# Attention phase: software pipeline carried across loop trips with a peeled last trip, and max-search work interleaved differently on TensorE and VectorE

A Trainium2 kernel in raw Bass, reviewed for correctness before it was run.

## The reference

~~~python
import numpy as np
import jax
import jax.numpy as jnp
def _softmax(x, axis=-1):
    return jax.nn.softmax(x, axis=axis)
def _gelu(x):
    return jax.nn.gelu(x, approximate=True)
def _silu(x):
    return jax.nn.silu(x)
def _sigmoid(x):
    return jax.nn.sigmoid(x)
def _layernorm(x, axis=-1, eps=1e-05):
    m = jnp.mean(x, axis=axis, keepdims=True)
    v = jnp.var(x, axis=axis, keepdims=True)
    return (x - m) / jnp.sqrt(v + eps)
def _scatter_add(tgt, idx, src, axis=0):
    return tgt.at[idx].add(src)
def _segment_sum(src, seg, n):
    return jax.ops.segment_sum(src, seg, n)
kernel_name = 'mk_prb_d1_jaxref_r4_e6b66f'
def setup_inputs(seed: int=0):
    np.random.seed(seed)
    _w = jnp.asarray
    def _L0_attn_setup():
        import jax, jax.numpy as jnp
        import numpy as np
        N_HEAD = 16
        R = 8
        THRESHOLD = 0.1
        def _causal_attention(Q, K, V):
            D = Q.shape[-1]
            scores = jnp.einsum('bhqd,bhkd->bhqk', Q, K) / jnp.sqrt(jnp.asarray(D, Q.dtype))
            T = Q.shape[2]
            causal = jnp.tril(jnp.ones((T, T), dtype=bool))
            scores = jnp.where(causal, scores, jnp.asarray(-jnp.inf, scores.dtype))
            probs = jax.nn.softmax(scores, axis=-1)
            return jnp.einsum('bhqk,bhkd->bhqd', probs, V)
        key = jax.random.key(seed)
        k1, k2, k3 = jax.random.split(key, 3)
        B, T, C = (2, 512, 512)
        fused_dim = 3 * C
        x = jax.random.normal(k1, (B, T, C), dtype=jnp.float32)
        W_attn = jax.random.normal(k2, (fused_dim, C), dtype=jnp.float32) * (1.0 / np.sqrt(C))
        W_proj = jax.random.normal(k3, (C, C), dtype=jnp.float32) * (1.0 / np.sqrt(C))
        w_std = jnp.ones((N_HEAD,), dtype=jnp.float32) * 0.5
        w_rec = jnp.ones((N_HEAD,), dtype=jnp.float32) * 0.3
        return {'x': x, 'W_attn': W_attn, 'W_proj': W_proj, 'w_std': w_std, 'w_rec': w_rec}
    _L0_attn_in = _L0_attn_setup()
    def _L0_ffn_setup():
        import jax, jax.numpy as jnp
        import numpy as np
        B, S, H, I = (1, 64, 512, 1536)
        def _quantized_matmul(x, w, scale):
            wq = w.astype(jnp.float8_e4m3fn).astype(x.dtype)
            y = jnp.einsum('bsi,io->bso', x, wq)
            return y * scale
        key = jax.random.key(seed)
        ks = jax.random.split(key, 7)
        return {'x': jax.random.normal(ks[0], (B, S, H), dtype=jnp.float32), 'gate_w': jax.random.normal(ks[1], (H, I), dtype=jnp.float32) * 0.02, 'up_w': jax.random.normal(ks[2], (H, I), dtype=jnp.float32) * 0.02, 'down_w': jax.random.normal(ks[3], (I, H), dtype=jnp.float32) * 0.02, 'gate_scale': jax.random.uniform(ks[4], (I,), dtype=jnp.float32, minval=0.5, maxval=1.5), 'up_scale': jax.random.uniform(ks[5], (I,), dtype=jnp.float32, minval=0.5, maxval=1.5), 'down_scale': jax.random.uniform(ks[6], (H,), dtype=jnp.float32, minval=0.5, maxval=1.5)}
    _L0_ffn_in = _L0_ffn_setup()
    _d = {'L0_attn_x': _L0_attn_in['x'], 'L0_attn_W_attn': _L0_attn_in['W_attn'], 'L0_attn_W_proj': _L0_attn_in['W_proj'], 'L0_attn_w_std': _L0_attn_in['w_std'], 'L0_attn_w_rec': _L0_attn_in['w_rec'], 'L0_ffn_gate_w': _L0_ffn_in['gate_w'], 'L0_ffn_up_w': _L0_ffn_in['up_w'], 'L0_ffn_down_w': _L0_ffn_in['down_w'], 'L0_ffn_gate_scale': _L0_ffn_in['gate_scale'], 'L0_ffn_up_scale': _L0_ffn_in['up_scale'], 'L0_ffn_down_scale': _L0_ffn_in['down_scale']}
    _x0 = _d['L0_attn_x']
    _d['L0_attn_x'] = jax.random.normal(jax.random.fold_in(jax.random.key(seed), 1), (1, 4096, 512), dtype=_x0.dtype)
    del _x0
    return _d
def reference(L0_attn_x, L0_attn_W_attn, L0_attn_W_proj, L0_attn_w_std, L0_attn_w_rec, L0_ffn_gate_w, L0_ffn_up_w, L0_ffn_down_w, L0_ffn_gate_scale, L0_ffn_up_scale, L0_ffn_down_scale):
    def _L0_attn_ref(x, W_attn, W_proj, w_std, w_rec):
        import jax, jax.numpy as jnp
        import numpy as np
        N_HEAD = 16
        R = 8
        THRESHOLD = 0.1
        def _causal_attention(Q, K, V):
            D = Q.shape[-1]
            scores = jnp.einsum('bhqd,bhkd->bhqk', Q, K) / jnp.sqrt(jnp.asarray(D, Q.dtype))
            T = Q.shape[2]
            causal = jnp.tril(jnp.ones((T, T), dtype=bool))
            scores = jnp.where(causal, scores, jnp.asarray(-jnp.inf, scores.dtype))
            probs = jax.nn.softmax(scores, axis=-1)
            return jnp.einsum('bhqk,bhkd->bhqd', probs, V)
        B, T, C = x.shape
        H = N_HEAD
        head_dim = C // H
        D_std = head_dim - R
        q_std_end = H * D_std
        k_std_end = q_std_end + H * D_std
        v_end = k_std_end + C
        q_low_end = v_end + H * R
        fused = jnp.einsum('btc,fc->btf', x, W_attn)
        def split_heads(a, d):
            return a.reshape(B, T, H, d).transpose(0, 2, 1, 3)
        Q_std = split_heads(fused[..., :q_std_end], D_std)
        K_std = split_heads(fused[..., q_std_end:k_std_end], D_std)
        V = split_heads(fused[..., k_std_end:v_end], head_dim)
        Q_low = split_heads(fused[..., v_end:q_low_end], R)
        K_low = split_heads(fused[..., q_low_end:], R)
        use_ra = (w_rec > THRESHOLD).reshape(1, H, 1, 1)
        ws = jnp.sqrt(jnp.clip(w_std, 1e-08, None)).reshape(1, H, 1, 1)
        wr = jnp.sqrt(jnp.clip(w_rec, 1e-08, None)).reshape(1, H, 1, 1)
        Qf_low = jnp.where(use_ra, wr * K_low, ws * Q_low)
        Kf_low = jnp.where(use_ra, wr * Q_low, ws * K_low)
        Qf = jnp.concatenate([ws * Q_std, Qf_low], axis=-1)
        Kf = jnp.concatenate([ws * K_std, Kf_low], axis=-1)
        out = _causal_attention(Qf, Kf, V)
        out = out.transpose(0, 2, 1, 3).reshape(B, T, C)
        return jnp.einsum('btc,oc->bto', out, W_proj)
    def _L0_ffn_ref(x, gate_w, up_w, down_w, gate_scale, up_scale, down_scale):
        import jax, jax.numpy as jnp
        import numpy as np
        B, S, H, I = (1, 64, 512, 1536)
        def _quantized_matmul(x, w, scale):
            wq = w.astype(jnp.float8_e4m3fn).astype(x.dtype)
            y = jnp.einsum('bsi,io->bso', x, wq)
            return y * scale
        gate = jax.nn.silu(_quantized_matmul(x, gate_w, gate_scale))
        up = _quantized_matmul(x, up_w, up_scale)
        fuse = gate * up
        return _quantized_matmul(fuse, down_w, down_scale)
    x = L0_attn_x
    xn = _layernorm(x, axis=-1)
    x = x + _L0_attn_ref(xn, L0_attn_W_attn, L0_attn_W_proj, L0_attn_w_std, L0_attn_w_rec) + _L0_ffn_ref(xn, L0_ffn_gate_w, L0_ffn_up_w, L0_ffn_down_w, L0_ffn_gate_scale, L0_ffn_up_scale, L0_ffn_down_scale)
    return x
_drawn_inputs = setup_inputs
def setup_inputs(seed=0):
    import zlib
    import numpy as np
    out = dict(_drawn_inputs(seed))
    spreads = {'L0_attn_w_std': (0.5, 0.2), 'L0_attn_w_rec': (0.30000001192092896, 0.6)}
    factors = {}
    for name, (base, spread) in spreads.items():
        noise = np.random.default_rng([zlib.crc32(name.encode()), seed]).standard_normal(out[name].shape)
        drawn = base * np.exp(spread * noise) if base else spread * noise
        out[name] = jnp.asarray(drawn.astype(out[name].dtype))
    for name, factor in factors.items():
        out[name] = (out[name] * factor).astype(out[name].dtype)
    return out
~~~

## The kernel before

This version passed the check below.

Parts that the change does not touch are left out, as marked.

~~~python
import math
import concourse.bass as bass
from concourse import mybir
from contextlib import ExitStack
F32 = mybir.dt.float32
F16 = mybir.dt.float16
BF16 = mybir.dt.bfloat16
F8 = mybir.dt.float8e4
ALU = mybir.AluOpType
ACT = mybir.ActivationFunctionType
AX = mybir.AxisListType
P = 128
T = 4096
C = 512
H = 16
D = C // H
R = 8
DS = D - R
I = 1536
CC = C // P
IT = I // P
QT = 512
NT = T // QT
TB = QT // P
NB = T // P
ROWS = 3 * D
THRESHOLD = 0.1
EPS = 1e-5
MASKED = -1e30
LIFT = 18 * math.log(2.0) * math.sqrt(D)
EXP_SCALE = 1.0 / math.sqrt(D)
def setup_phase(nc, a, keep, ph):
    with ExitStack() as ctx:
        sem = lambda name: ctx.enter_context(nc.semaphore(name))
        sb = lambda name, shape, dt: ctx.enter_context(nc.sbuf_tensor(name, shape, dt))
# ... lines 36 to 93 left out
        @block.gpsimd
        def _(pool):
            nc.gpsimd.memset(keep["ident"][:, :], 0.0).then_inc(mask_zero, 1)
            nc.gpsimd.memset(keep["ident16"][:, :], 0.0).then_inc(mask_zero, 1)
            nc.gpsimd.memset(keep["mask_kq"][:, :], 0.0).then_inc(mask_zero, 1)
            nc.gpsimd.memset(keep["mask_qk"][:, :], 0.0).then_inc(mask_zero, 1)
            nc.gpsimd.memset(ph["v_parts"][:, :, :, 3, :], 1.0).then_inc(ones_done, 1)
            pool.wait_ge(mask_zero, 4)
            for m in (keep["ident"], keep["ident16"]):
                nc.gpsimd.affine_select(out=m[:, :], in_=m[:, :], compare_op=ALU.not_equal, fill=1.0,
# ... lines 104 to 111 left out
            for n, (_, c, kind) in enumerate(loads):
                pool.wait_ge(ffn_cast, n + 1)
                nc.gpsimd.tensor_copy(ffn_dst(c, kind), stage8[:, n % 2, :]).then_inc(ffn_wide, 1)
        @block.scalar
        def _(act):
# ... lines 117 to 142 left out
        def _(dve):
# ... lines 144 to 151 left out
            for t in range(NT):
                dve.wait_ge(x_in[t], 16)
                for b in range(t * TB, (t + 1) * TB):
                    nc.vector.bn_stats(stats[:, b, :], keep["x"][:, b, :]).then_inc(stats_done, 1)
            dve.wait_ge(stats_done, NB)
            for b in range(NB):
# ... lines 158 to 179 left out
            dve.wait_ge(raw_in, 32)
            def spread(row, width):
                return row.unsqueeze(2).broadcast_to([P, H, width])
            for k in (0, 1):
# ... lines 184 to 210 left out
def token_phase(nc, a, keep, ph, scratch):
    with ExitStack() as ctx:
        sem = lambda name: ctx.enter_context(nc.semaphore(name))
        sb = lambda name, shape, dt: ctx.enter_context(nc.sbuf_tensor(name, shape, dt))
# ... lines 215 to 223 left out
        ps = [ctx.enter_context(nc.psum_tensor(f"tok_ps{n}", [P, QT], F32)) for n in range(8)]
# ... lines 225 to 249 left out
        NQK = 2 * CC
        NACC = NQK + 2 * TB
# ... lines 252 to 260 left out
        def _(pe):
            with pe.Fori(0, NT) as t:
                for b in range(TB):
                    pe.wait_ge(xn_ready, t * TB + (b + 1))
                    for c in range(CC):
# ... lines 266 to 270 left out
                        nc.tensor.transpose(bank[:, 0:P], xn[:, b % 2, c * P:(c + 1) * P],
                                            keep["ident"][:, :]).then_inc(turned, 1)
                pe.wait_ge(xt_ready, t * CC * TB + CC * TB)
                pe.wait_ge(xtl_ready, t * CC * TB + CC * TB)
                for n in range(NQK + TB):
# ... lines 276 to 279 left out
                    for c in range(CC):
# ... lines 281 to 284 left out
                        else:
                            b = n - NQK
                            mm = nc.tensor.matmul(acc[n % 2][:, :], xt[:, c, b * P:(b + 1) * P],
                                                  w_v[:, c, :], start=(c == 0), stop=(c == CC - 1))
                    mm.then_inc(acc_ready, 1)
                for i in range(IT):
                    for k in (0, 1):
# ... lines 292 to 296 left out
                        for c in range(CC):
                            for part in (0, 1):
                                mm = nc.tensor.matmul(gu[k][i % 2][:, :],
# ... lines 300 to 302 left out
                                                      stop=(c == CC - 1 and part == 1))
                        mm.then_inc(gate_ready if k == 0 else up_ready, 1)
                pe.wait_ge(fuse_mid, t * IT + IT)
                pe.wait_ge(fuse_low, t * IT + IT)
                for b in range(TB):
# ... lines 308 to 311 left out
                    for i in range(IT):
                        for part in range(3):
                            mm = nc.tensor.matmul(acc[b % 2][:, :],
# ... lines 315 to 317 left out
                                                  stop=(i == IT - 1 and part == 2))
                    mm.then_inc(acc_ready, 1)
        @block.scalar
        def _(act):
            with act.Fori(0, NT) as t:
                for n in range(CC * TB):
                    b, c = n // CC, n % CC
                    act.wait_ge(turned, t * CC * TB + (n + 1))
                    nc.scalar.activation(xt[:, c, b * P:(b + 1) * P], turn[n % 2][:, 0:P], ACT.Copy)
                    nc.scalar.activation(xt_part[:, 0, c, b * P:(b + 1) * P], turn[n % 2][:, 0:P],
                                         ACT.Copy).then_inc(xt_ready, 1)
                for n in range(NQK):
                    act.wait_ge(acc_ready, t * NACC + (n + 1))
                    act.wait_ge(qk_saved[n % 2], (t * (NQK // 2) + (n // 2 + 1)) * 32)
                    nc.scalar.activation(qk_part[:, n % 2, 0, :], acc[n % 2][:, :], ACT.Copy)\
                        .then_inc(high_ready, 1)
                for b in range(TB):
                    act.wait_ge(acc_ready, t * NACC + (NQK + b + 1))
                    act.wait_ge(v_saved[b % 2], (t * (TB // 2) + (b // 2 + 1)) * 16)
                    nc.scalar.activation(v_parts[:, b % 2, :, 0, :],
                                         acc[b % 2][:, :].rearrange("p (h d) -> p h d", h=H),
                                         ACT.Copy).then_inc(high_ready, 1)
                    act.wait_ge(low_ready, t * (NQK + TB) + (NQK + b + 1))
                    nc.scalar.activation(v_parts[:, b % 2, :, 1, :],
                                         v_rest[:, b % 2, :].rearrange("p (h d) -> p h d", h=H),
                                         ACT.Copy).then_inc(v_mid, 1)
                for i in range(IT + 2):
                    if i < IT:
# ... lines 346 to 348 left out
                        nc.scalar.activation(gate[:, i % 2, :], gu[0][i % 2][:, :], ACT.Silu,
                                             scale=ph["gu_scale"][:, 0, i:i + 1])\
                            .then_inc(silu_ready, 1)
                    if 1 <= i <= IT:
                        act.wait_ge(fuse_ready, t * IT + i)
                        nc.scalar.activation(fuse_part[:, 0, i - 1, :], fuse[:, (i - 1) % 2, :],
                                             ACT.Copy).then_inc(fuse_high, 1)
                    if i >= 2:
                        act.wait_ge(fuse_rem, t * IT + (i - 1))
                        nc.scalar.activation(fuse_part[:, 1, i - 2, :], fuse_rest[:, i % 2, :],
                                             ACT.Copy).then_inc(fuse_mid, 1)
                act.wait_ge(acc_ready, t * NACC + NACC)
        @block.gpsimd
        def _(pool):
            with pool.Fori(0, NT) as t:
                for i in range(IT + 1):
                    if i < IT:
                        pool.wait_ge(fuse_high, t * IT + (i + 1))
                        if i >= 2:
                            pool.wait_ge(fuse_mid, t * IT + (i - 1))
                            pool.wait_ge(fuse_low, t * IT + (i - 1))
                        nc.gpsimd.tensor_tensor(fuse_rest[:, i % 2, :], fuse[:, i % 2, :],
                                                fuse_part[:, 0, i, :], ALU.subtract)\
                            .then_inc(fuse_rem, 1)
                    if i >= 1:
                        pool.wait_ge(fuse_mid, t * IT + i)
                        nc.gpsimd.tensor_tensor(fuse_part[:, 2, i - 1, :], fuse_rest[:, (i - 1) % 2, :],
                                                fuse_part[:, 1, i - 1, :], ALU.subtract)\
                            .then_inc(fuse_low, 1)
        @block.vector
        def _(dve):
            dve.sem_inc(down_scaled, 2)
            with dve.Fori(0, NT) as t:
                for b in range(TB):
                    if b >= 2:
                        dve.wait_ge(turned, t * CC * TB + CC * (b - 1))
                    nc.vector.tensor_scalar(xn[:, b % 2, :], keep["x"][:, bass.ds(t * TB + b, 1), :]
                                            .rearrange("p b c -> p (b c)"),
                                            ph["mean"][:, bass.ds(t * TB + b, 1)],
                                            ph["rstd"][:, bass.ds(t * TB + b, 1)],
                                            ALU.subtract, ALU.mult).then_inc(xn_ready, 1)
                    if b >= 1:
                        low_parts(dve, t, b - 1)
                low_parts(dve, t, TB - 1)
                for n in range(NQK):
                    dve.wait_ge(high_ready, t * (NQK + TB) + (n + 1))
                    nc.vector.tensor_tensor(qk_part[:, n % 2, 1, :], acc[n % 2][:, :],
                                            qk_part[:, n % 2, 0, :], ALU.subtract)\
                        .then_inc(low_ready, 1)
                for b in range(TB):
# ... lines 399 to 401 left out
                    nc.vector.tensor_tensor(v_rest[:, b % 2, :].rearrange("p (h d) -> p h d", h=H),
                                            acc[b % 2][:, :].rearrange("p (h d) -> p h d", h=H),
                                            v_parts[:, b % 2, :, 0, :], ALU.subtract)\
                        .then_inc(low_ready, 1)
                    dve.wait_ge(v_mid, t * TB + (b + 1))
                    nc.vector.tensor_tensor(v_parts[:, b % 2, :, 2, :],
                                            v_rest[:, b % 2, :].rearrange("p (h d) -> p h d", h=H),
                                            v_parts[:, b % 2, :, 1, :], ALU.subtract)\
                        .then_inc(v_low, 1)
                for i in range(IT):
# ... lines 412 to 419 left out
                for b in range(TB):
# ... lines 421 to 425 left out
                    dve.wait_ge(down_scaled, t * TB + (b + 1 + 2))
                    xb = keep["x"][:, bass.ds(t * TB + b, 1), :].rearrange("p b c -> p (b c)")
                    nc.vector.tensor_tensor(xb, xb, ffn_out[:, b % 2, :], ALU.add)\
                        .then_inc(down_added, 1)
        @block.sync
        def _(sp):
            for k in (0, 1):
                sp.sem_inc(qk_saved[k], 32)
                sp.sem_inc(v_saved[k], 16)
            with sp.Fori(0, NT) as t:
                for n in range(NQK):
                    sp.wait_ge(low_ready, t * (NQK + TB) + (n + 1))
                    for part in (0, 1):
                        sp.dma_start(scratch["qk"][n // CC, part, (n % CC) * P:(n % CC + 1) * P,
                                                   bass.ds(t * QT, QT)],
                                     qk_part[:, n % 2, part, :]).then_inc(qk_saved[n % 2], 16)
                for b in range(TB):
                    sp.wait_ge(v_low, t * TB + (b + 1))
                    sp.dma_start(scratch["v"][bass.ds(t * QT + b * P, P), :, :],
                                 v_parts[:, b % 2, :, :, :].rearrange("p h k d -> p h (k d)"))\
                        .then_inc(v_saved[b % 2], 16)
            for k in (0, 1):
                sp.wait_ge(qk_saved[k], (NT * (NQK // 2) + 1) * 32)
                sp.wait_ge(v_saved[k], (NT * (TB // 2) + 1) * 16)
def score_pairs():
    pairs = []
    for i in range(NT):
        for j in range(0, TB * i, 2):
            pairs.append((i, [(j, 0, 0, QT, False), (j + 1, 0, QT, QT, False)]))
        j = TB * i
        pairs.append((i, [(j, 0, 0, QT, True), (j + 1, P, QT, QT - P, True)]))
        pairs.append((i, [(j + 2, 2 * P, 0, QT - 2 * P, True), (j + 3, 3 * P, 2 * P, QT - 3 * P, True)]))
    return pairs
def max_chunks():
    chunks = []
    for r in range(NB):
        for k in range(0, (r + 1) * P, QT):
            width = min(QT, (r + 1) * P - k)
            chunks.append((r, k, width, k + width == (r + 1) * P))
    return chunks
PAIRS = score_pairs()
CHUNKS = max_chunks()
NPAIR = len(PAIRS)
NCHUNK = len(CHUNKS)
FIRST_SLOT = 4
LAST_SLOT = NPAIR - 4
PV_LAG = 2
OUT_LAG = 1
NP_BUF = 4
SPLIT = 640
def chunks_at(slot):
    span = LAST_SLOT - FIRST_SLOT
    lo, hi = (min(max((s - FIRST_SLOT) * NCHUNK // span, 0), NCHUNK) for s in (slot, slot + 1))
    return range(lo, hi)
def attention_phase(nc, keep, scratch):
    with ExitStack() as ctx:
        sem = lambda name: ctx.enter_context(nc.semaphore(name))
        sb = lambda name, shape, dt: ctx.enter_context(nc.sbuf_tensor(name, shape, dt))
        q_sb = [sb(f"q_sb{k}", [P, T], F16) for k in (0, 1)]
        k_sb = [sb(f"k_sb{k}", [P, T], F16) for k in (0, 1)]
        v_sb = [sb(f"v_sb{k}", [P, NB, P], BF16) for k in (0, 1)]
        probs = sb("probs", [P, NP_BUF, 2 * QT], F32)
        probs_low = sb("probs_low", [P, NP_BUF, 2 * QT], F16)
        out_sb = sb("out_sb", [P, 2, QT], F32)
        row_max = sb("row_max", [P, NB, NT], F32)
        head_max = sb("head_max", [P, NB], F32)
        shift = sb("shift", [NB, P], F16)
        scores = [ctx.enter_context(nc.psum_tensor(f"scores{n}", [P, 2 * QT], F32)) for n in (0, 1)]
        search = [ctx.enter_context(nc.psum_tensor(f"search{n}", [P, QT], F32)) for n in (0, 1)]
        out_ps = [ctx.enter_context(nc.psum_tensor(f"out_ps{n}", [P, QT], F32)) for n in (0, 1)]
        probs_high = probs[:, :, :].rearrange("p b q -> p (b q)").bitcast(BF16)\
            .rearrange("p (b q two) -> p b q two", b=NP_BUF, two=2)
        filled = sem("filled")
        qk_loaded = [sem("qk_loaded0"), sem("qk_loaded1")]
        v_loaded = [sem("v_loaded0"), sem("v_loaded1")]
        shift_loaded = [sem("shift_loaded0"), sem("shift_loaded1")]
        scores_ready = sem("scores_ready")
        exp_done = sem("exp_done")
        low_pool = sem("low_pool")
        low_dve = sem("low_dve")
        pv_done = sem("pv_done")
        out_copied = sem("out_copied")
        out_saved = [sem("out_saved0"), sem("out_saved1")]
        search_ready = sem("search_ready")
        search_used = sem("search_used")
# ... lines 511 to 513 left out
        block = ctx.enter_context(nc.Block())
        def pe_search(pe, base, b, c):
            r, k, width, diag = CHUNKS[c]
            bank = search[c % 2]
            if c == 0:
                pe.wait_ge(qk_loaded[b], base["loads"][b])
                if base is not first:
                    pe.wait_ge(shift_ready, base["head"])
            if c >= 2:
                pe.wait_ge(search_used, base["chunk"] + (c - 1))
            mm = nc.tensor.matmul(bank[:, 0:width], q_sb[b][0:ROWS, r * P:(r + 1) * P],
                                  k_sb[b][0:ROWS, k:k + width], start=True, stop=not diag)
            if diag:
                mm = nc.tensor.matmul(bank[:, width - P:width], keep["ident16"][:, :],
                                      keep["mask_qk"][:, :], start=False, stop=True)
            mm.then_inc(search_ready, 1)
        def dve_search(dve, base, c):
            r, k, width, _ = CHUNKS[c]
            dve.wait_ge(search_ready, base["chunk"] + (c + 1))
            nc.vector.reduce_max(row_max[:, r, k // QT:k // QT + 1], search[c % 2][:, 0:width], AX.X)\
                .then_inc(search_used, 1)
        def dve_max(dve, base):
            dve.wait_ge(search_used, base["chunk"] + NCHUNK)
            nc.vector.reduce_max(head_max[:, :], row_max[:, :, :], AX.X).then_inc(max_ready, 1)
        def pe_turn(pe, base):
            pe.wait_ge(max_ready, base["head"] + 1)
            nc.tensor.transpose(search[0][0:NB, 0:P], head_max[:, :], keep["ident"][:, :])\
                .then_inc(max_turned, 1)
        def dve_shift(dve, base, b):
            dve.wait_ge(max_turned, base["head"] + 1)
            dve.wait_ge(shift_loaded[1 - b], base["shifts"][1 - b])
            nc.vector.tensor_scalar(shift[:, :], search[0][0:NB, 0:P], -1.0, LIFT, ALU.mult, ALU.add)\
                .then_inc(shift_ready, 1)
        def sp_shift(sp, base, b):
            sp.wait_ge(shift_ready, base["head"] + 1)
            sp.dma_start(q_sb[b][ROWS:ROWS + 1, :],
                         shift[:, :]).then_inc(shift_loaded[b], 16)
        def sp_load(sp, head, b):
            rows = bass.ds(head * D, D)
            for at, part in ((0, 0), (1, 0), (2, 1)):
                sp.dma_start(q_sb[b][at * D:(at + 1) * D, :], scratch["qk"][0, part, rows, :])\
                    .then_inc(qk_loaded[b], 16)
            for at, part in ((0, 0), (1, 1), (2, 0)):
                sp.dma_start(k_sb[b][at * D:(at + 1) * D, :], scratch["qk"][1, part, rows, :])\
                    .then_inc(qk_loaded[b], 16)
            sp.dma_start(v_sb[b][:, :, :], scratch["v"].rearrange("(n p) h m -> p n h m", p=P)
                         [:, :, bass.ds(head, 1), :].rearrange("p n h m -> p n (h m)"))\
                .then_inc(v_loaded[b], 16)
        def search_base(it, s):
            b = 1 - s
            return {"chunk": it * (2 * NCHUNK) + (s + 1) * NCHUNK, "head": it * 2 + (s + 1),
                    "loads": {b: (it + (1 if s == 0 else 2)) * 96},
                    "shifts": {s: (it + 1) * 16}}
        first = {"chunk": 0, "head": 0, "loads": {0: 96}, "shifts": {1: 0}}
        @block.gpsimd
        def _(pool):
            for b in (0, 1):
                nc.gpsimd.memset(k_sb[b][ROWS:ROWS + 1, :], 1.0).then_inc(filled, 1)
                pool.wait_ge(filled, b + 1)
            nc.gpsimd.memset(row_max[:, :, :], MASKED).then_inc(filled, 1)
            with pool.Fori(0, H // 2) as it:
                for s in (0, 1):
                    for k in range(NPAIR):
                        n = s * NPAIR + k
                        pool.wait_ge(exp_done, it * (2 * NPAIR) + (n + 1))
                        pool.wait_ge(pv_done, it * (2 * NPAIR) + (n + 1))
                        width = min(SPLIT, sum(st[3] for st in PAIRS[k][1]))
                        nc.gpsimd.tensor_tensor(probs_low[:, n % NP_BUF, 0:width],
                                                probs[:, n % NP_BUF, 0:width],
                                                probs_high[:, n % NP_BUF, 0:width, 1],
                                                ALU.subtract).then_inc(low_pool, 1)
        @block.tensor
        def _(pe):
            pe.sem_inc(pv_done, NP_BUF)
            pe.wait_ge(filled, 3)
            for c in range(NCHUNK):
                pe_search(pe, first, 0, c)
            pe_turn(pe, first)
            with pe.Fori(0, H // 2) as it:
                def score_pair(n):
                    s, k = divmod(n, NPAIR)
                    if k == 0:
                        pe.wait_ge(shift_loaded[s], (it + 1) * 16)
                    if n >= 2:
                        pe.wait_ge(exp_done, it * (2 * NPAIR) + (n - 1))
                    i, steps = PAIRS[k]
                    for j, q0, col, width, diag in steps:
                        out = scores[n % 2][:, col:col + width]
                        mm = nc.tensor.matmul(out, k_sb[s][0:ROWS + 1, j * P:(j + 1) * P],
                                              q_sb[s][0:ROWS + 1, i * QT + q0:(i + 1) * QT],
                                              start=True, stop=not diag)
                        if diag:
                            mm = nc.tensor.matmul(out[:, 0:P], keep["ident16"][:, :],
                                                  keep["mask_kq"][:, :], start=False, stop=True)
                    mm.then_inc(scores_ready, 1)
                def product_pair(n):
                    s, k = divmod(n, NPAIR)
                    i, steps = PAIRS[k]
                    tile = s * NT + i
                    if k == 0:
                        pe.wait_ge(v_loaded[s], (it + 1) * 16)
                    if steps[0][0] == 0:
                        pe.wait_ge(out_copied, it * (2 * NT) + (tile + 1))
                    pe.wait_ge(low_pool, it * (2 * NPAIR) + (n + 1))
                    if sum(st[3] for st in steps) > SPLIT:
                        pe.wait_ge(low_dve, it * (2 * NDVE) + (dve_before(n) + 1))
                    for j, q0, col, width, _ in steps:
                        for part in (0, 1):
                            rhs = (probs_high[:, n % NP_BUF, col:col + width, 1] if part == 0
                                   else probs_low[:, n % NP_BUF, col:col + width])
                            mm = nc.tensor.matmul(out_ps[tile % 2][:, q0:QT], v_sb[s][:, j, :], rhs,
                                                  start=(j == 0 and part == 0),
                                                  stop=(j == TB * (i + 1) - 1 and part == 1))
                    mm.then_inc(pv_done, 1)
                score_pair(0)
                for n in range(2 * NPAIR + PV_LAG):
                    if n + 1 < 2 * NPAIR:
                        score_pair(n + 1)
                    if n < 2 * NPAIR:
                        s, k = divmod(n, NPAIR)
                        base = search_base(it, s)
                        for c in chunks_at(k):
                            pe_search(pe, base, 1 - s, c)
                        if k == LAST_SLOT:
                            pe_turn(pe, base)
                    if n >= PV_LAG:
                        product_pair(n - PV_LAG)
        @block.vector
        def _(dve):
            dve.wait_ge(filled, 3)
            for c in range(NCHUNK):
                dve_search(dve, first, c)
            dve_max(dve, first)
            dve.wait_ge(max_turned, 1)
            nc.vector.tensor_scalar(shift[:, :], search[0][0:NB, 0:P], -1.0, LIFT, ALU.mult, ALU.add)\
                .then_inc(shift_ready, 1)
            with dve.Fori(0, H // 2) as it:
                for n in range(2 * NPAIR):
                    s, k = divmod(n, NPAIR)
                    base = search_base(it, s)
                    for c in chunks_at(k):
                        dve_search(dve, base, c)
                    if k == LAST_SLOT - 1:
                        dve_max(dve, base)
                    if k == LAST_SLOT + 1:
                        dve_shift(dve, base, 1 - s)
                    total = sum(st[3] for st in PAIRS[k][1])
                    if total > SPLIT:
                        dve.wait_ge(exp_done, it * (2 * NPAIR) + (n + 1))
                        dve.wait_ge(pv_done, it * (2 * NPAIR) + (n + 1))
                        nc.vector.tensor_tensor(probs_low[:, n % NP_BUF, SPLIT:total],
                                                probs[:, n % NP_BUF, SPLIT:total],
                                                probs_high[:, n % NP_BUF, SPLIT:total, 1],
                                                ALU.subtract).then_inc(low_dve, 1)
        @block.scalar
        def _(act):
            act.sem_inc(out_copied, 2)
            with act.Fori(0, H // 2) as it:
                for n in range(2 * NPAIR + PV_LAG + OUT_LAG):
                    if n < 2 * NPAIR:
                        s, k = divmod(n, NPAIR)
                        width = sum(st[3] for st in PAIRS[k][1])
                        act.wait_ge(scores_ready, it * (2 * NPAIR) + (n + 1))
                        act.wait_ge(pv_done, it * (2 * NPAIR) + (n + 1))
                        nc.scalar.activation(probs[:, n % NP_BUF, 0:width], scores[n % 2][:, 0:width],
                                             ACT.Exp, scale=EXP_SCALE).then_inc(exp_done, 1)
                    m = n - PV_LAG - OUT_LAG
                    if m >= 0 and (m % NPAIR == NPAIR - 1 or PAIRS[m % NPAIR][0] != PAIRS[m % NPAIR + 1][0]):
                        tile = (m // NPAIR) * NT + PAIRS[m % NPAIR][0]
                        act.wait_ge(pv_done, it * (2 * NPAIR) + (m + 1 + NP_BUF))
                        act.wait_ge(out_saved[tile % 2], it * (NT * 16) + (tile // 2 + 1) * 16)
                        nc.scalar.activation(out_sb[:, tile % 2, :], out_ps[tile % 2][:, :], ACT.Copy)\
                            .then_inc(out_copied, 1)
        @block.sync
        def _(sp):
            for b in (0, 1):
                sp.sem_inc(out_saved[b], 16)
            sp_load(sp, 0, 0)
            sp_shift(sp, first, 0)
            with sp.Fori(0, H // 2) as it:
                for s in (0, 1):
                    sp.wait_ge(pv_done, it * (2 * NPAIR) + (s * NPAIR + NP_BUF))
                    sp_load(sp, it * 2 + 1 if s == 0 else (it * 2 + 2) % H, 1 - s)
                    for i in range(NT):
                        tile = s * NT + i
                        if i == NT - 1:
                            sp_shift(sp, search_base(it, s), 1 - s)
                        sp.wait_ge(out_copied, it * (2 * NT) + (tile + 1 + 2))
                        sp.dma_start(scratch["out"][:, bass.ds(it * (2 * D) + s * D, D), i * QT:(i + 1) * QT],
                                     out_sb[:, tile % 2, :]).then_inc(out_saved[tile % 2], 16)
            for b in (0, 1):
                sp.wait_ge(out_saved[b], ((H // 2) * NT + 1) * 16)
                sp.wait_ge(v_loaded[b], (H // 2 + 1 - b) * 16)
                sp.wait_ge(shift_loaded[b], (H // 2 + 1 - b) * 16)
def dve_before(n):
    return sum(1 for m in range(n) if sum(st[3] for st in PAIRS[m % NPAIR][1]) > SPLIT)
NDVE = dve_before(NPAIR)
def output_phase(nc, a, keep, scratch, out):
    with ExitStack() as ctx:
        sem = lambda name: ctx.enter_context(nc.semaphore(name))
        sb = lambda name, shape, dt: ctx.enter_context(nc.sbuf_tensor(name, shape, dt))
        w_proj = sb("w_proj", [P, CC, C], F32)
        parts = sb("parts", [P, 2, CC, 4, QT], F32)
        attn = sb("attn", [P, 2, CC, QT], F32)
        ps = [ctx.enter_context(nc.psum_tensor(f"proj_ps{n}", [P, C], F32)) for n in range(4)]
        w_in = sem("w_in")
        parts_in = [sem("parts_in0"), sem("parts_in1")]
        summed = sem("summed")
        attn_step = sem("attn_step")
        proj_ready = sem("proj_ready")
        y_ready = sem("y_ready")
        y_saved = sem("y_saved")
        block = ctx.enter_context(nc.Block())
        def add_tile(dve, t):
            for b in range(t * TB, (t + 1) * TB):
                dve.wait_ge(proj_ready, b + 1)
                nc.vector.tensor_tensor(keep["x"][:, b, :], ps[b % 4][:, :], keep["x"][:, b, :], ALU.add)\
                    .then_inc(y_ready, 1)
        @block.sync
        def _(sp):
            for t in range(NT):
                if t >= 2:
                    sp.wait_ge(attn_step, 3 * (t - 1))
                for c in range(CC):
                    sp.dma_start(parts[:, t % 2, c, :, :],
                                 scratch["out"][:, c * P:(c + 1) * P, t * QT:(t + 1) * QT]
                                 .rearrange("k r q -> r k q")).then_inc(parts_in[t % 2], 16)
        @block.gpsimd
        def _(pool):
            for t in range(NT):
                pool.wait_ge(parts_in[t % 2], 16 * CC * (t // 2 + 1))
                nc.gpsimd.tensor_tensor(parts[:, t % 2, :, 0, :], parts[:, t % 2, :, 0, :],
                                        parts[:, t % 2, :, 1, :], ALU.add).then_inc(summed, 1)
        @block.vector
        def _(dve):
            for t in range(NT):
                dve.wait_ge(parts_in[t % 2], 16 * CC * (t // 2 + 1))
                pt = parts[:, t % 2, :, :, :]
# ... lines 752 to 760 left out
                if t >= 1:
                    add_tile(dve, t - 1)
            add_tile(dve, NT - 1)
        @block.tensor
        def _(pe):
            pe.wait_ge(w_in, 16)
            for t in range(NT):
                pe.wait_ge(attn_step, 3 * (t + 1))
                for b in range(t * TB, (t + 1) * TB):
                    if b >= 4:
                        pe.wait_ge(y_ready, b - 3)
                    for c in range(CC):
                        mm = nc.tensor.matmul(ps[b % 4][:, :],
                                              attn[:, t % 2, c, (b % TB) * P:(b % TB + 1) * P],
                                              w_proj[:, c, :], start=(c == 0), stop=(c == CC - 1))
                    mm.then_inc(proj_ready, 1)
        @block.scalar
        def _(act):
            act.dma_start(w_proj[:, :, :], a["w_proj"].rearrange("(c p) f -> p c f", p=P)).then_inc(w_in, 16)
            for t in range(NT):
                act.wait_ge(y_ready, (t + 1) * TB)
                act.dma_start(out[t * QT:(t + 1) * QT, :].rearrange("(b p) c -> p b c", p=P),
                              keep["x"][:, t * TB:(t + 1) * TB, :]).then_inc(y_saved, 16)
            act.wait_ge(y_saved, 16 * NT)
def build(nc, a, out):
    scratch = {
        "qk": nc.dram_tensor("qk_scratch", (2, 2, C, T), F16).ap(),
        "v": nc.dram_tensor("v_scratch", (T, H, P), BF16).ap(),
        "out": nc.dram_tensor("out_scratch", (4, C, T), F32).ap(),
    }
    with ExitStack() as ctx:
        sb = lambda c, name, shape, dt: c.enter_context(nc.sbuf_tensor(name, shape, dt))
        keep = {
            "x": sb(ctx, "x_sb", [P, NB, C], F32),
            "ident": sb(ctx, "ident", [P, P], F32),
            "ident16": sb(ctx, "ident16", [P, P], BF16),
            "mask_kq": sb(ctx, "mask_kq", [P, P], BF16),
            "mask_qk": sb(ctx, "mask_qk", [P, P], BF16),
        }
        with ExitStack() as early:
            ph = {
                "w_qk": sb(early, "w_qk_sb", [P, 2, CC, C], F32),
# ... lines 803 to 811 left out
            }
            with ExitStack() as st:
                ph["stage"] = sb(st, "stage", [P, 3, I], F32)
                setup_phase(nc, a, keep, ph)
            token_phase(nc, a, keep, ph, scratch)
        attention_phase(nc, keep, scratch)
        output_phase(nc, a, keep, scratch, out)
def kernel(**inputs):
    import numpy as _np
    import concourse.bacc as _bacc
    from concourse import mybir as _mybir
    from concourse.bass_utils import run_bass_kernel_spmd as _run
    arr = {n: _np.asarray(v) for n, v in inputs.items()}
    w = arr["L0_attn_W_attn"]
# ... lines 826 to 842 left out
    data = {n: _np.ascontiguousarray(v) for n, v in data.items()}
    nc = _bacc.Bacc("TRN2", target_bir_lowering=False, num_devices=1)
    args = {n: nc.dram_tensor(f"in_{n}", v.shape, _mybir.dt.from_np(v.dtype), kind="ExternalInput").ap()
            for n, v in data.items()}
    out = nc.dram_tensor("out", (T, C), F32, kind="ExternalOutput").ap()
    build(nc, args, out)
    r = _run(nc, [{f"in_{n}": v for n, v in data.items()}], core_ids=[0])
    return r.results[0]["out"].reshape(1, T, C)
~~~

## The change

The attention loop used to drain its score, exp and product pipeline at the end of every two-head trip. The new version peels a prologue and a last trip, so that each of TensorE and ScalarE runs ahead into the next trip's first pairs. It also drops the wrap-around reload and search after the last head. Max-search matmuls now sit between the two product steps of a slot, VectorE takes the low-part subtraction after one search chunk, and the search ends two slots earlier.

~~~diff
--- before.py
+++ after.py
@@ -465,11 +465,12 @@
     return chunks
 PAIRS = score_pairs()
 CHUNKS = max_chunks()
 NPAIR = len(PAIRS)
+NIT = 2 * NPAIR
 NCHUNK = len(CHUNKS)
 FIRST_SLOT = 4
-LAST_SLOT = NPAIR - 4
+LAST_SLOT = NPAIR - 6
 PV_LAG = 2
 OUT_LAG = 1
 NP_BUF = 4
 SPLIT = 640
@@ -561,84 +562,98 @@
                 .then_inc(v_loaded[b], 16)
         def search_base(it, s):
             b = 1 - s
             return {"chunk": it * (2 * NCHUNK) + (s + 1) * NCHUNK, "head": it * 2 + (s + 1),
-                    "loads": {b: (it + (1 if s == 0 else 2)) * 96},
-                    "shifts": {s: (it + 1) * 16}}
+                    "loads": {b: it * 96 + (1 if s == 0 else 2) * 96},
+                    "shifts": {s: it * 16 + 16}}
         first = {"chunk": 0, "head": 0, "loads": {0: 96}, "shifts": {1: 0}}
         @block.gpsimd
         def _(pool):
             for b in (0, 1):
                 nc.gpsimd.memset(k_sb[b][ROWS:ROWS + 1, :], 1.0).then_inc(filled, 1)
                 pool.wait_ge(filled, b + 1)
             nc.gpsimd.memset(row_max[:, :, :], MASKED).then_inc(filled, 1)
             with pool.Fori(0, H // 2) as it:
-                for s in (0, 1):
-                    for k in range(NPAIR):
-                        n = s * NPAIR + k
-                        pool.wait_ge(exp_done, it * (2 * NPAIR) + (n + 1))
-                        pool.wait_ge(pv_done, it * (2 * NPAIR) + (n + 1))
-                        width = min(SPLIT, sum(st[3] for st in PAIRS[k][1]))
-                        nc.gpsimd.tensor_tensor(probs_low[:, n % NP_BUF, 0:width],
-                                                probs[:, n % NP_BUF, 0:width],
-                                                probs_high[:, n % NP_BUF, 0:width, 1],
-                                                ALU.subtract).then_inc(low_pool, 1)
+                for n in range(NIT):
+                    pool.wait_ge(exp_done, it * NIT + (n + 1))
+                    pool.wait_ge(pv_done, it * NIT + (n + 1))
+                    width = min(SPLIT, width_of(n))
+                    nc.gpsimd.tensor_tensor(probs_low[:, n % NP_BUF, 0:width],
+                                            probs[:, n % NP_BUF, 0:width],
+                                            probs_high[:, n % NP_BUF, 0:width, 1],
+                                            ALU.subtract).then_inc(low_pool, 1)
         @block.tensor
         def _(pe):
             pe.sem_inc(pv_done, NP_BUF)
             pe.wait_ge(filled, 3)
             for c in range(NCHUNK):
                 pe_search(pe, first, 0, c)
             pe_turn(pe, first)
-            with pe.Fori(0, H // 2) as it:
-                def score_pair(n):
-                    s, k = divmod(n, NPAIR)
+            def score_pair(it, n):
+                head, k = divmod(n, NPAIR)
+                s = head % 2
+                if k == 0:
+                    pe.wait_ge(shift_loaded[s], it * 16 + (head // 2 + 1) * 16)
+                if n >= 2 or it is not 0:
+                    pe.wait_ge(exp_done, it * NIT + (n - 1))
+                i, steps = PAIRS[k]
+                for j, q0, col, width, diag in steps:
+                    out = scores[n % 2][:, col:col + width]
+                    mm = nc.tensor.matmul(out, k_sb[s][0:ROWS + 1, j * P:(j + 1) * P],
+                                          q_sb[s][0:ROWS + 1, i * QT + q0:(i + 1) * QT],
+                                          start=True, stop=not diag)
+                    if diag:
+                        mm = nc.tensor.matmul(out[:, 0:P], keep["ident16"][:, :],
+                                              keep["mask_kq"][:, :], start=False, stop=True)
+                mm.then_inc(scores_ready, 1)
+            def product_step(it, n, x):
+                head, k = divmod(n, NPAIR)
+                s = head % 2
+                i, steps = PAIRS[k]
+                tile = head * NT + i
+                j, q0, col, width, _ = steps[x]
+                if x == 0:
                     if k == 0:
-                        pe.wait_ge(shift_loaded[s], (it + 1) * 16)
-                    if n >= 2:
-                        pe.wait_ge(exp_done, it * (2 * NPAIR) + (n - 1))
-                    i, steps = PAIRS[k]
-                    for j, q0, col, width, diag in steps:
-                        out = scores[n % 2][:, col:col + width]
-                        mm = nc.tensor.matmul(out, k_sb[s][0:ROWS + 1, j * P:(j + 1) * P],
-                                              q_sb[s][0:ROWS + 1, i * QT + q0:(i + 1) * QT],
-                                              start=True, stop=not diag)
-                        if diag:
-                            mm = nc.tensor.matmul(out[:, 0:P], keep["ident16"][:, :],
-                                                  keep["mask_kq"][:, :], start=False, stop=True)
-                    mm.then_inc(scores_ready, 1)
-                def product_pair(n):
-                    s, k = divmod(n, NPAIR)
-                    i, steps = PAIRS[k]
-                    tile = s * NT + i
-                    if k == 0:
-                        pe.wait_ge(v_loaded[s], (it + 1) * 16)
-                    if steps[0][0] == 0:
+                        pe.wait_ge(v_loaded[s], it * 16 + (head // 2 + 1) * 16)
+                    if j == 0:
                         pe.wait_ge(out_copied, it * (2 * NT) + (tile + 1))
-                    pe.wait_ge(low_pool, it * (2 * NPAIR) + (n + 1))
-                    if sum(st[3] for st in steps) > SPLIT:
+                    pe.wait_ge(low_pool, it * NIT + (n + 1))
+                    if width_of(n) > SPLIT:
                         pe.wait_ge(low_dve, it * (2 * NDVE) + (dve_before(n) + 1))
-                    for j, q0, col, width, _ in steps:
-                        for part in (0, 1):
-                            rhs = (probs_high[:, n % NP_BUF, col:col + width, 1] if part == 0
-                                   else probs_low[:, n % NP_BUF, col:col + width])
-                            mm = nc.tensor.matmul(out_ps[tile % 2][:, q0:QT], v_sb[s][:, j, :], rhs,
-                                                  start=(j == 0 and part == 0),
-                                                  stop=(j == TB * (i + 1) - 1 and part == 1))
+                for part in (0, 1):
+                    rhs = (probs_high[:, n % NP_BUF, col:col + width, 1] if part == 0
+                           else probs_low[:, n % NP_BUF, col:col + width])
+                    mm = nc.tensor.matmul(out_ps[tile % 2][:, q0:QT], v_sb[s][:, j, :], rhs,
+                                          start=(j == 0 and part == 0),
+                                          stop=(j == TB * (i + 1) - 1 and part == 1))
+                if x == len(steps) - 1:
                     mm.then_inc(pv_done, 1)
-                score_pair(0)
-                for n in range(2 * NPAIR + PV_LAG):
-                    if n + 1 < 2 * NPAIR:
-                        score_pair(n + 1)
-                    if n < 2 * NPAIR:
-                        s, k = divmod(n, NPAIR)
-                        base = search_base(it, s)
-                        for c in chunks_at(k):
-                            pe_search(pe, base, 1 - s, c)
-                        if k == LAST_SLOT:
-                            pe_turn(pe, base)
+            def slot(it, n, last=False):
+                if n + 1 < NIT or not last:
+                    score_pair(it, n + 1)
+                head, k = divmod(n, NPAIR)
+                base = search_base(it, head) if head < 2 and not (last and head == 1) else None
+                work = list(chunks_at(k)) if base else []
+                for x in (0, 1):
+                    for c in work[x:x + 1]:
+                        pe_search(pe, base, 1 - head, c)
                     if n >= PV_LAG:
-                        product_pair(n - PV_LAG)
+                        product_step(it, n - PV_LAG, x)
+                for c in work[2:]:
+                    pe_search(pe, base, 1 - head, c)
+                if base and k == LAST_SLOT:
+                    pe_turn(pe, base)
+            score_pair(0, 0)
+            for n in range(PV_LAG):
+                slot(0, n)
+            with pe.Fori(0, H // 2 - 1) as it:
+                for n in range(PV_LAG, NIT + PV_LAG):
+                    slot(it, n)
+            for n in range(PV_LAG, NIT):
+                slot(H // 2 - 1, n, last=True)
+            for n in range(NIT - PV_LAG, NIT):
+                for x in (0, 1):
+                    product_step(H // 2 - 1, n, x)
         @block.vector
         def _(dve):
             dve.wait_ge(filled, 3)
             for c in range(NCHUNK):
@@ -646,68 +661,90 @@
             dve_max(dve, first)
             dve.wait_ge(max_turned, 1)
             nc.vector.tensor_scalar(shift[:, :], search[0][0:NB, 0:P], -1.0, LIFT, ALU.mult, ALU.add)\
                 .then_inc(shift_ready, 1)
-            with dve.Fori(0, H // 2) as it:
-                for n in range(2 * NPAIR):
-                    s, k = divmod(n, NPAIR)
-                    base = search_base(it, s)
-                    for c in chunks_at(k):
-                        dve_search(dve, base, c)
-                    if k == LAST_SLOT - 1:
-                        dve_max(dve, base)
-                    if k == LAST_SLOT + 1:
-                        dve_shift(dve, base, 1 - s)
-                    total = sum(st[3] for st in PAIRS[k][1])
-                    if total > SPLIT:
-                        dve.wait_ge(exp_done, it * (2 * NPAIR) + (n + 1))
-                        dve.wait_ge(pv_done, it * (2 * NPAIR) + (n + 1))
-                        nc.vector.tensor_tensor(probs_low[:, n % NP_BUF, SPLIT:total],
-                                                probs[:, n % NP_BUF, SPLIT:total],
-                                                probs_high[:, n % NP_BUF, SPLIT:total, 1],
-                                                ALU.subtract).then_inc(low_dve, 1)
+            def slot(it, n, last=False):
+                head, k = divmod(n, NPAIR)
+                base = None if last and head == 1 else search_base(it, head)
+                work = list(chunks_at(k)) if base else []
+                for c in work[0:1]:
+                    dve_search(dve, base, c)
+                total = width_of(n)
+                if total > SPLIT:
+                    dve.wait_ge(exp_done, it * NIT + (n + 1))
+                    dve.wait_ge(pv_done, it * NIT + (n + 1))
+                    nc.vector.tensor_tensor(probs_low[:, n % NP_BUF, SPLIT:total],
+                                            probs[:, n % NP_BUF, SPLIT:total],
+                                            probs_high[:, n % NP_BUF, SPLIT:total, 1],
+                                            ALU.subtract).then_inc(low_dve, 1)
+                for c in work[1:]:
+                    dve_search(dve, base, c)
+                if base and k == LAST_SLOT - 1:
+                    dve_max(dve, base)
+                if base and k == LAST_SLOT + 1:
+                    dve_shift(dve, base, 1 - head)
+            with dve.Fori(0, H // 2 - 1) as it:
+                for n in range(NIT):
+                    slot(it, n)
+            for n in range(NIT):
+                slot(H // 2 - 1, n, last=True)
         @block.scalar
         def _(act):
             act.sem_inc(out_copied, 2)
-            with act.Fori(0, H // 2) as it:
-                for n in range(2 * NPAIR + PV_LAG + OUT_LAG):
-                    if n < 2 * NPAIR:
-                        s, k = divmod(n, NPAIR)
-                        width = sum(st[3] for st in PAIRS[k][1])
-                        act.wait_ge(scores_ready, it * (2 * NPAIR) + (n + 1))
-                        act.wait_ge(pv_done, it * (2 * NPAIR) + (n + 1))
-                        nc.scalar.activation(probs[:, n % NP_BUF, 0:width], scores[n % 2][:, 0:width],
-                                             ACT.Exp, scale=EXP_SCALE).then_inc(exp_done, 1)
-                    m = n - PV_LAG - OUT_LAG
-                    if m >= 0 and (m % NPAIR == NPAIR - 1 or PAIRS[m % NPAIR][0] != PAIRS[m % NPAIR + 1][0]):
-                        tile = (m // NPAIR) * NT + PAIRS[m % NPAIR][0]
-                        act.wait_ge(pv_done, it * (2 * NPAIR) + (m + 1 + NP_BUF))
-                        act.wait_ge(out_saved[tile % 2], it * (NT * 16) + (tile // 2 + 1) * 16)
-                        nc.scalar.activation(out_sb[:, tile % 2, :], out_ps[tile % 2][:, :], ACT.Copy)\
-                            .then_inc(out_copied, 1)
+            def exp_pair(it, n):
+                act.wait_ge(scores_ready, it * NIT + (n + 1))
+                act.wait_ge(pv_done, it * NIT + (n + 1))
+                nc.scalar.activation(probs[:, n % NP_BUF, 0:width_of(n)], scores[n % 2][:, 0:width_of(n)],
+                                     ACT.Exp, scale=EXP_SCALE).then_inc(exp_done, 1)
+            def copy_output(it, n):
+                head, k = divmod(n, NPAIR)
+                i = PAIRS[k][0]
+                if k < NPAIR - 1 and PAIRS[k + 1][0] == i:
+                    return
+                tile = head * NT + i
+                act.wait_ge(pv_done, it * NIT + (n + 1 + NP_BUF))
+                act.wait_ge(out_saved[tile % 2], it * (NT * 16) + (tile // 2 + 1) * 16)
+                nc.scalar.activation(out_sb[:, tile % 2, :], out_ps[tile % 2][:, :], ACT.Copy)\
+                    .then_inc(out_copied, 1)
+            LAG = PV_LAG + OUT_LAG
+            for n in range(LAG):
+                exp_pair(0, n)
+            with act.Fori(0, H // 2 - 1) as it:
+                for n in range(LAG, NIT + LAG):
+                    exp_pair(it, n)
+                    copy_output(it, n - LAG)
+            for n in range(LAG, NIT + LAG):
+                if n < NIT:
+                    exp_pair(H // 2 - 1, n)
+                copy_output(H // 2 - 1, n - LAG)
         @block.sync
         def _(sp):
             for b in (0, 1):
                 sp.sem_inc(out_saved[b], 16)
             sp_load(sp, 0, 0)
             sp_shift(sp, first, 0)
-            with sp.Fori(0, H // 2) as it:
-                for s in (0, 1):
-                    sp.wait_ge(pv_done, it * (2 * NPAIR) + (s * NPAIR + NP_BUF))
-                    sp_load(sp, it * 2 + 1 if s == 0 else (it * 2 + 2) % H, 1 - s)
-                    for i in range(NT):
-                        tile = s * NT + i
-                        if i == NT - 1:
-                            sp_shift(sp, search_base(it, s), 1 - s)
-                        sp.wait_ge(out_copied, it * (2 * NT) + (tile + 1 + 2))
-                        sp.dma_start(scratch["out"][:, bass.ds(it * (2 * D) + s * D, D), i * QT:(i + 1) * QT],
-                                     out_sb[:, tile % 2, :]).then_inc(out_saved[tile % 2], 16)
+            def head(it, s, last=False):
+                if not last:
+                    sp.wait_ge(pv_done, it * NIT + (s * NPAIR + NP_BUF))
+                    sp_load(sp, it * 2 + (s + 1), 1 - s)
+                for i in range(NT):
+                    tile = s * NT + i
+                    if i == NT - 1 and not last:
+                        sp_shift(sp, search_base(it, s), 1 - s)
+                    sp.wait_ge(out_copied, it * (2 * NT) + (tile + 1 + 2))
+                    sp.dma_start(scratch["out"][:, bass.ds(it * (2 * D) + s * D, D), i * QT:(i + 1) * QT],
+                                 out_sb[:, tile % 2, :]).then_inc(out_saved[tile % 2], 16)
+            with sp.Fori(0, H // 2 - 1) as it:
+                head(it, 0)
+                head(it, 1)
+            head(H // 2 - 1, 0)
+            head(H // 2 - 1, 1, last=True)
             for b in (0, 1):
                 sp.wait_ge(out_saved[b], ((H // 2) * NT + 1) * 16)
-                sp.wait_ge(v_loaded[b], (H // 2 + 1 - b) * 16)
-                sp.wait_ge(shift_loaded[b], (H // 2 + 1 - b) * 16)
+def width_of(n):
+    return sum(st[3] for st in PAIRS[n % NPAIR][1])
 def dve_before(n):
-    return sum(1 for m in range(n) if sum(st[3] for st in PAIRS[m % NPAIR][1]) > SPLIT)
+    return sum(1 for m in range(n) if width_of(m) > SPLIT)
 NDVE = dve_before(NPAIR)
 def output_phase(nc, a, keep, scratch, out):
     with ExitStack() as ctx:
         sem = lambda name: ctx.enter_context(nc.semaphore(name))
~~~

## The check

The check is the build for the chip, then a run in the instruction-level simulator with its race detector on. The run must end, and the outputs must be finite and agree with the reference within bounds. The ways it can end:

A. it passes
B. a data race: two accesses to the same memory (SBUF, PSUM or DRAM) that nothing orders, a PSUM bank conflict among them
C. a semaphore race: a wait that different increments can meet, or an increment or clear that is not ordered with a wait and can change what the wait sees
D. deadlock or hang: instructions wait on each other for ever, whether the build finds the cycle, the simulator stops, or the run times out
E. NaN or inf turns up in an output or on the way
F. wrong values: finite, but they differ from the reference by more than the check allows
G. a read of memory that was never written or still holds another tile's data, or an access out of bounds
H. the build refuses the kernel: no space, an operand or instruction that the hardware rules do not allow, or a check of the builder such as low-precision accumulation
I. the chip stops the program with an error

## The review, before the run

Constants: `NPAIR` = 72, `NIT` = 144, `NCHUNK` = 144. `LAST_SLOT` = 66, so `chunks_at` spreads chunks over slots 4 to 65, two or three each. Slot 65 ends at 62*144//62 = 144, so none is lost. `dve_max` runs in slot 65, `pe_turn` in 66 and `dve_shift` in 67.

**Trip coverage.**
- PE issues scores 0 to 2 before the loop. Trip `it` issues `n+1` = 3..146, and the last trip stops at 143 through `n + 1 < NIT or not last`.
- Products are 0..143 per trip. The last trip does 0..141 in slots, then 142 and 143.
- ScalarE does exps 0..2, then 3..146 per trip, then 3..143. Copies cover 0..143 each trip.
- Each pair runs once. 144 is a multiple of 2 and of `NP_BUF` = 4, so slot parities survive the boundary.

**Score banks (least trusted place: the trip boundary).** The old code skipped the exp wait for `n` < 2 because the pipeline had drained. Now `score_pair(it, 144)` waits for `exp_done` ≥ it*144+143, which is exp 142, the last reader of `scores[0]`. Pair 145 waits for exp 143. Only the literal `it` = 0 with `n` < 2 skips the wait, on fresh banks.

**Probs.** Exp 144 waits for `pv_done` ≥ it*144+145. With the initial 4, that is product 140, which used the same slot. GpSimd and VectorE keep the same waits.

**Output banks.** Product 0 of the next trip waits for `out_copied` ≥ (it+1)*16+1. After the initial 2, this means tiles up to 14 are copied, so `out_ps[0]` is free. Tile 15 sits in `out_ps[1]` and is checked at tile 1. Its copy follows exp 146, whose score comes from PE slot 145, so there is no cycle. Search matmuls between product steps write other banks and leave the open `out_ps` group alone.

**Q/K/V reload.** `sp.wait_ge(pv_done, it * NIT + (s * NPAIR + NP_BUF))` covers every product of the buffer's previous head. Its scores precede those on PE. Early scores 144 to 146 read buffer 0, while the next load targets buffer 1. Loaded heads are 0, then `it*2+1` and `it*2+2`, then 15, so no wrap is needed.

**Shift chain.** Score 144 waits for `shift_loaded[0]` ≥ it*16+32, which matches the first shift plus `it`+1 later ones. The shift is made in VectorE slot 139, four slots before PE needs it. SP reaches `sp_shift` after tile 14's copy (product 127), so it does not block. `dve_shift` waits for the previous shift DMA through `it * 16 + 16`.

**Search banks.** Chunk `c` waits for use of `c-2`. The third chunk of a slot needs that slot's first chunk, which VectorE takes before its low part. The second needs only the previous slot. VectorE's low(n) needs score n from PE slot n-1, and PE slot n's product needs low(n-2). The order is acyclic. The transpose into `search[0]` follows `max_ready`, and the next chunk 0 waits for `shift_ready`.

**Removed final waits.** No wrap load remains. The last `v_loaded`, `qk_loaded` and `shift_loaded` values are all awaited by PE: 8 loads per buffer, with `shift_loaded` ending at 128 on both. `out_saved` ends at 65*16 = 1040, as the SP wait asks.

**Last trip.** PE and VectorE both drop head 1's search through `base` being None, and SP drops its load and shift with `last`. The three agree. `low_dve` counts 2*`NDVE` per trip, and `width_of` takes `n` modulo 72.

**Build.** `it is not 0` draws only a Python warning. `width_of` is defined before `NDVE` uses it and before `attention_phase` is called. Static `bass.ds` with integers was already used for head 0. SBUF and PSUM allocations are unchanged, and the code is about twice as long in this phase.

**Numerics.** The operations and the accumulation order per bank are unchanged, and `row_max` entries above the diagonal stay `MASKED`.

Chances: A 91%, B 2%, C 1%, D 3%, E 0.5%, F 1%, G 0.5%, H 1%, I 0%.

Forecast: A.

## The result

The version passed the check.

## Which parts matter

Each of these was run through the same check:

- the change without its part at lines 575 to 584 (from `for s in (0, 1):`) of the kernel before: passed the check
- the change without its part at lines 592 to 640 (from `with pe.Fori(0, H // 2) as it:`) of the kernel before: deadlocked ("DeadlockException: Deadlock detected! / simulate(): machine quiescent with 5 timeline(s) still parked — deadlock: /   core 0 I-10317: parked on SemWait { wait: SyncWait { sync_type: semaphore, id: 162, ant_name: Some("out_copied"), wait_mode: sem_ge_imm, wait_value: Some(124), wait_reg: None }, receive_overhead_ns: 0 }")

## Why

**Result.** The version passed, and the two part-removed runs separate a neutral part from a necessary one.

**GpSimd loop (lines 575 to 584).** Without this part the kernel also passed. The old text and the new text wait on the same counts: `it * (2 * NPAIR)` equals `it * NIT`, and both cover pairs 0 to 143. It is a rewrite with no effect on ordering.

**TensorE loop (lines 592 to 640).** With the old loop kept, the run deadlocked. The old PE runs eight full trips and searches for a next head even in the second head of the last trip.
- In slot 76 there (72 + 4), code order is `score_pair(77)`, then `pe_search` for chunk 0, then `product_pair(74)`. Chunk 0 waits for `qk_loaded[0]` ≥ 7\*96 + 192 = 864.
- The only increments come from SP: the first load, plus `head(it, 1)` for `it` 0 to 6, which make 8\*96 = 768. `head(H // 2 - 1, 1, last=True)` loads nothing, so 864 never comes.
- Products 72 and 73 are issued, which finishes tile 8; product 74, the first of tile 9, is not. `out_copied` stops at 2 + 112 + 9 = 123.
- SP's wait for tile 9 is `it * (2 * NT) + (tile + 1 + 2)` = 112 + 12 = 124. That is the printed `out_copied` wait with `wait_value: Some(124)`.

The printed line is the victim. The missing load behind it is counted from the code, since only one of the five parked timelines is printed. In the new code PE and VectorE drop that search and SP drops its load and shift, by `not (last and head == 1)`, `base = None if last and head == 1` and `not last`.

**Score banks at the trip boundary.** Old PE skipped the exp wait for `n` < 2 because the pipeline had drained. New pairs 144 and 145 have `n >= 2` and wait for exps 142 and 143, the last readers of their banks. The first scores issued in any later trip's numbering have `n` = 3, so the clause `it is not 0` never decides anything. Numbering them 0 and 1 with the old rule would have let PE overwrite a bank under ScalarE (not run).

**Shift at the boundary.** Score 144 waits for `shift_loaded[0]` ≥ it\*16 + 32. The first shift and those of `head(0..it, 1)` supply exactly that. SP's `sp_shift` stands before its wait on tile 15. ScalarE places exp 144 before the copy of tile 15, and exp 144 needs score 144. With `sp_shift` after the tile 15 wait, SP would wait for that copy while PE waited for the shift: a cycle (not run).

**Slots carried over.** Slots 0 and 1 of later trips run as `n` = 144 and 145 with `base` None. No chunk is lost, because `FIRST_SLOT` = 4 is above `PV_LAG` = 2.

**Reuse of buffers.** Exp 144 waits for product 140, the previous user of its `probs` slot. In the next trip, product 0 waits for tile 14's copy, and tile 1's first product waits for tile 15's. The load into buffer 1 waits for product 143.

**Not settled.** The VectorE, ScalarE and SP parts and the `LAST_SLOT` change were not removed alone. Nothing shown says whether the new order is faster.

## On a chip

A simulator pass leaves any speed gain on a chip unmeasured. By the code, the search matmuls placed between the two product steps write other PSUM tensors than the open `out_ps` group, and the Trainium skill ("PSUM — Partial Sum Buffer") limits a first matmul's clearing of status bits to its own bank, so the accumulation should hold there too. No chip run is shown.

## The review in hindsight

The forecast was right. Two steps carried it: the trip-by-trip coverage count (scores to 146, products to 143, copies to 143) and the sentence "PE and VectorE both drop head 1's search through `base` being None, and SP drops its load and shift with `last`. The three agree." The run with the old TensorE loop shows how much hung on that agreement: with one engine still searching, the kernel deadlocks in the last trip.

The review called the trip boundary the least trusted place, while the only failing run shown breaks at the dropped last search. It did hold the decisive number, "8 loads per buffer", but used it only to justify the removed final waits. Setting 8\*96 = 768 against the 864 that one more search would ask for would have shown what the three conditions protect.

On the shift it found the right order ("SP reaches `sp_shift` after tile 14's copy"). It did not say that this now has to stand before the wait on tile 15, since exp 144 precedes that copy on ScalarE. It also did not note that `it is not 0` is redundant. Neither gap affects the forecast.

## What to carry to other kernels

When the last trip of a loop is peeled to drop useless work, list every engine that produces, consumes or waits for that work and check that all drop it under the same condition. Compare the semaphore's final total with the highest value any wait still asks for. In a deadlock report the printed wait may be a victim: work out from its value which tile it stands for, then walk each engine's code order back to a count that nobody raises.
